# A change to a kernel

A Trainium2 kernel in raw Bass. Each change is traced through the code before it is run; then its result is given, and at the end why.

## The inputs

The reference program's inputs, by name, type and shape:

~~~text
L0_attn_x: float32 [16, 256, 128]
L0_attn_Wq: float32 [1024, 128]
L0_attn_Wk: float32 [256, 128]
L0_attn_Wv: float32 [256, 128]
L0_attn_Wo: float32 [128, 1024]
L0_attn_qA: float32 [8, 128]
L0_attn_qB: float32 [1024, 8]
L0_attn_kA: float32 [8, 128]
L0_attn_kB: float32 [256, 8]
L0_attn_vA: float32 [8, 128]
L0_attn_vB: float32 [256, 8]
L0_attn_oA: float32 [8, 1024]
L0_attn_oB: float32 [128, 8]
L0_ffn_router_w: float32 [8, 128]
L0_ffn_router_b: float32 [8]
L0_ffn_lang_w: float32 [4, 128]
L0_ffn_lang_b: float32 [4]
L0_ffn_w1: float32 [8, 128, 512]
L0_ffn_b1: float32 [8, 512]
L0_ffn_w2: float32 [8, 512, 128]
L0_ffn_b2: float32 [8, 128]
L1_attn_W_qkv: float32 [128, 384]
L1_attn_b_qkv: float32 [384]
L1_attn_W_out: float32 [128, 128]
L1_attn_b_out: float32 [128]
L1_ffn_gw: float32 [128, 32]
L1_ffn_gb: float32 [32]
L1_ffn_w1: float32 [32, 128, 64]
L1_ffn_b1: float32 [32, 64]
L1_ffn_w3: float32 [32, 128, 64]
L1_ffn_b3: float32 [32, 64]
L1_ffn_w2: float32 [32, 64, 128]
L1_ffn_b2: float32 [32, 128]
L1_ffn_sw1: float32 [128, 128]
L1_ffn_sb1: float32 [128]
L1_ffn_sw3: float32 [128, 128]
L1_ffn_sb3: float32 [128]
L1_ffn_sw2: float32 [128, 128]
L1_ffn_sb2: float32 [128]
~~~

## The kernel

This version passes the check below. Parts that the changes do not touch are left out, as marked.

~~~python
from contextlib import ExitStack
import numpy as np
import concourse.bass as bass
from concourse import mybir
F32 = mybir.dt.float32
F32R = mybir.dt.float32r
U32 = mybir.dt.uint32
I32 = mybir.dt.int32
ACT = mybir.ActivationFunctionType
ALU = mybir.AluOpType
AX_X = mybir.AxisListType.X
P = 128
NB, S, D = 16, 256, 128
T = S // P
NQ, NKV, HD = 16, 4, 64
HALF = HD // 2
RANK = 8
LORA_SCALE = 16 / RANK
E0, H0, NLANG = 8, 512, 4
C0 = E0 * H0 // P
NH1, HD1, PAD1 = 16, 8, 32
G1 = NH1 * PAD1 // P
# ... lines 23 to 26 left out
LN_EPS = 1e-5
THETA = 10000.0
FILLS0, FILLS1 = [0, 1, 3, 5, 7, 9, 11], [12, 13, 14, 15]
QKV_ORDER = [(0, 2), (1, 2), (0, 0), (1, 0), (0, 1), (1, 1)]
B_ROUTE0, B_GATE1, B_QKV1, B_OUT1 = 0, 12, 44, 428
B_ALL = B_OUT1 + D
class Chain:
    def __init__(self, eng, sem):
        self.eng, self.sem, self.n = eng, sem, 0
    def link(self, ins):
        self.n += 1
        ins.then_inc(self.sem, 1)
        self.eng.wait_ge(self.sem, self.n)
def transformer_layers(nc, a, out):
    with ExitStack() as ctx:
        def sb(name, shape, dt=F32):
            return ctx.enter_context(nc.sbuf_tensor(name, shape, dt))
# ... lines 44 to 57 left out
        rope = sb("rope", [P, T, 4, HALF])
        ident = sb("ident", [P, P])
        iota = sb("iota", [P, E1])
        x_in = sb("x_in", [P, T, D])
        xres_x, xres_y = sb("xres_x", [P, T, D]), sb("xres_y", [P, T, D])
        y_out = sb("y_out", [P, T, D])
        stats, mv, rstd = sb("stats", [P, T, 6]), sb("mv", [P, T, 2]), sb("rstd", [P, T])
        var, newton = sb("var", [P, T]), sb("newton", [P, T])
        xn = sb("xn", [P, 2, T, D])
        xT = sb("xT", [P, S])
        xT_h, xT_l = sb("xT_h", [P, 3, S], F32R), sb("xT_l", [P, 3, S], F32R)
        q_stk = sb("q_stk", [P, T, NQ, 2 * HD])
        k_stk = sb("k_stk", [P, T, NKV, 2, 2 * HD])
        v0 = sb("v0", [P, T, NKV, HD])
        qT = sb("qT", [P, NQ, S], F32R)
        kT = sb("kT", [P, NKV, 2, S], F32R)
        nmax = sb("nmax", [P, 4, T])
        psums = sb("psums", [P, 4, T])
        rsums = sb("rsums", [P, 4, T])
        prob = sb("prob", [P, 3, T, S])
        probT = sb("probT", [P, 3, 2, S])
        hT = sb("hT", [P, 8, S])
        aT = hT
# ... lines 81 to 101 left out
        bank = [ctx.enter_context(nc.psum_tensor(f"bank{i}", [P, 512], F32)) for i in range(8)]
        w_loaded = ctx.enter_context(nc.semaphore("w_loaded"))
        wqkv0_loaded = ctx.enter_context(nc.semaphore("wqkv0_loaded"))
        stage_loaded = ctx.enter_context(nc.semaphore("stage_loaded"))
        stage_split = ctx.enter_context(nc.semaphore("stage_split"))
        zeroed = ctx.enter_context(nc.semaphore("zeroed"))
        lora_ready = ctx.enter_context(nc.semaphore("lora_ready"))
        lora_used = ctx.enter_context(nc.semaphore("lora_used"))
        setup_dve = ctx.enter_context(nc.semaphore("setup_dve"))
        y_stored = ctx.enter_context(nc.semaphore("y_stored"))
        spread_loaded = ctx.enter_context(nc.semaphore("spread_loaded"))
        sems = []
        def signal(name):
            sems.append(ctx.enter_context(nc.semaphore(name)))
            return sems[-1]
        x_loaded = signal("x_loaded")
        x_taken = signal("x_taken")
        y_free = signal("y_free")
# ... lines 120 to 132 left out
        qkv1_ready = signal("qkv1_ready")
        stacked1 = signal("stacked1")
        turned = signal("turned")
        turned_out = signal("turned_out")
        head_turned = signal("head_turned")
        head_turned_out = signal("head_turned_out")
        scores_psum = signal("scores_psum")
        max_ready = signal("max_ready")
        exp_ready = signal("exp_ready")
        rsum_ready = signal("rsum_ready")
        prob_ready = signal("prob_ready")
        probT_psum = signal("probT_psum")
        probT_ready = signal("probT_ready")
        heads_done = signal("heads_done")
        aT0_ready = signal("aT0_ready")
# ... lines 148 to 182 left out
        with nc.Block(no_gpsimd_drain=True) as block:
            @block.sync
            def _(sp):
                sp.dma_start(stage3[:, 0:NQKV0], a["wqkv0"]).then_inc(wqkv0_loaded, 16)
                for n, (_, _, src, st) in enumerate(splits):
                    if n >= 1:
                        sp.wait_ge(stage_split, n)
                    sp.dma_start(st[:, 0:src.shape[1]], src).then_inc(stage_loaded, 16)
            @block.scalar
            def _(act):
                for dst, src in loads:
                    act.dma_start(dst, src).then_inc(w_loaded, 16)
                act.dma_start(x_in[:, :, :], a["x"][0]).then_inc(w_loaded, 16)
                act.dma_start(bias[:, :], a["bias"].partition_broadcast(P)).then_inc(w_loaded, 16)
                act.dma_start(wo0[:, :, :], a["wo0"]).then_inc(w_loaded, 16)
                act.wait_ge(zeroed, 5)
                act.dma_start(b2_0[0:E0, :], a["b2_0"]).then_inc(w_loaded, 16)
                act.dma_start(b2_1[0:2 * E1 + 1, :], a["b2_1"]).then_inc(w_loaded, 16)
                act.wait_ge(w_loaded, 16 * n_loads)
            @block.gpsimd
            def _(pool):
                pool.memset(b2_0[:, :], 0.0).then_inc(zeroed, 1)
                pool.memset(b2_1[:, :], 0.0).then_inc(zeroed, 1)
                pool.memset(cw0[:, :, :], 0.0).then_inc(zeroed, 1)
                pool.memset(cw1[:, :, :], 0.0).then_inc(zeroed, 1)
                pool.memset(qkv1[:, :, 3 * D:], 0.0).then_inc(zeroed, 1)
            @block.tensor
            def _(pe):
                pe.wait_ge(w_loaded, 16 * n_loads)
                for j in range(3):
                    c = 512 * j
                    if j < 2:
                        mm = pe.matmul(bank[j][:, :], lora_a[:, 0:D], lora_b[:, c:c + 512], start=True, stop=True)
                    else:
                        pe.matmul(bank[2][:, 0:256], lora_a[:, D:2 * D], lora_b[:, c:c + 256], start=True, stop=True)
                        mm = pe.matmul(bank[2][:, 256:512], lora_a[:, 2 * D:3 * D], lora_b[:, c + 256:c + 512],
                                       start=True, stop=True)
                    mm.then_inc(lora_ready, 1)
                for j in range(NQ // 2):
                    c = 3 * D + j * P
                    mm = pe.matmul(bank[3 + j // 4][:, (j % 4) * D:(j % 4 + 1) * D], lora_a[:, c:c + P],
                                   lora_b[:, NQKV0:NQKV0 + D], start=True, stop=True)
                mm.then_inc(lora_ready, 1)
            @block.vector
            def _(dve):
                own = Chain(dve, setup_dve)
                dve.wait_ge(wqkv0_loaded, 16)
                wq = stage3[:, 0:NQKV0]
                for j in range(3):
                    dve.wait_ge(lora_ready, j + 1)
                    c = slice(512 * j, 512 * (j + 1))
                    own.link(dve.scalar_tensor_tensor(out=wq[:, c], in0=bank[j][:, :], scalar=LORA_SCALE,
                                                      in1=wq[:, c], op0=ALU.mult, op1=ALU.add))
                own.link(dve.tensor_copy(wqkv0_h[:, :], wq))
                own.link(dve.tensor_tensor(wqkv0_l[:, :], wq, wqkv0_h[:, :].bitcast(F32), ALU.subtract))
                dve.wait_ge(lora_ready, 4)
                dve.wait_ge(w_loaded, 16 * n_loads)
                for j in range(2):
                    w = wo0[:, 4 * j:4 * j + 4, :].rearrange("p c d -> p (c d)")
                    own.link(dve.scalar_tensor_tensor(out=w, in0=bank[3 + j][:, :], scalar=LORA_SCALE,
                                                      in1=w, op0=ALU.mult, op1=ALU.add))
                for n, (high, low, src, st) in enumerate(splits):
                    dve.wait_ge(stage_loaded, 16 * (n + 1))
                    raw = st[:, 0:src.shape[1]]
                    own.link(dve.tensor_copy(high, raw))
                    if low is not None:
                        own.link(dve.tensor_tensor(low, raw, high.bitcast(F32), ALU.subtract))
                    dve.sem_inc(stage_split, 1)
                dve.wait_ge(zeroed, 5)
                own.link(dve.memset(cw1[:, :, 2 * E1:2 * E1 + 1], 1.0))
        nc.sync.sem_inc(y_stored, 16)
        def one_turn(x_on, y_on, q_on, x_next=None, y_of=None):
            heads = [(0, h) for h in range(NQ) if x_on] + [(1, h) for h in range(NH1) if y_on]
            first1 = NQ if x_on else 0
            turned_base = NQ // 2 - 1 if x_on else 0
            def s_bank(h):
                return bank[(0, 1, 7)[h % 3]]
            def fill_bank(n):
                return bank[2 + n if not x_on else 6]
            with nc.Block(no_gpsimd_drain=True) as block:
                @block.sync
                def _(sp):
                    if x_on:
                        sp.wait_ge(x_taken, 1)
                        sp.dma_start(x_in[:, :, :], a["x"][bass.ds(sp.snap(x_next), 1)].rearrange("a p t d -> p (a t) d"))\
                            .then_inc(x_loaded, 16)
                    if y_on:
                        sp.wait_ge(y_stored, y_of * 16 + 16)
                        sp.sem_inc(y_free, 1)
                        sp.wait_ge(y_ready, 1)
                        sp.dma_start(out[bass.ds(sp.snap(y_of), 1)].rearrange("a p t d -> p (a t) d"), y_out[:, :, :])\
                            .then_inc(y_stored, 16)
                    if x_on:
                        sp.wait_ge(x_loaded, 16)
                @block.tensor
                def _(pe):
                    def turn_xn(s, dst):
                        for t in range(T):
                            pe.wait_ge(normed[s], t + 1)
                            tr = pe.transpose(dst[:, t * P:(t + 1) * P], xn[:, s % 2, t, :], ident[:, :])
                        tr.then_inc(xT_psum[s], 1)
                    def three(dst, lh, ll, rh, rl):
                        pe.matmul(dst, lh, rl, start=True, stop=False)
                        pe.matmul(dst, ll, rh, start=False, stop=False)
                        return pe.matmul(dst, lh, rh, start=False, stop=True)
                    def fill(n, blocks):
                        if x_on and n >= 1:
                            pe.wait_ge(turned_out, n)
                        for j, block_in in enumerate(blocks):
                            tr = pe.transpose(fill_bank(n)[:, j * P:(j + 1) * P], block_in, ident[:, :])
                        tr.then_inc(turned, 1)
                    def fill_q0(pair):
                        fill(pair - 1, [q_stk[:, t, 2 * pair + j, :] for j in range(2) for t in range(T)])
                    def fill_1(n):
                        stk, g = (k_stk1, q_stk1)[n // 2], n % 2 * 2
                        pe.wait_ge(stacked1, T)
                        fill(turned_base + n, [stk[:, t, 4 * (g + j):4 * (g + j) + 4, :].rearrange("p h c -> p (h c)")
                                               for j in range(2) for t in range(T)])
                    def scores0(h, dst):
                        if h >= 2:
                            pe.wait_ge(turned_out, h // 2)
                        kv = h // (NQ // NKV)
                        for t in range(T):
                            q = qT[:, h, t * P:(t + 1) * P]
                            pe.matmul(dst[:, t * S:(t + 1) * S], q, kT[:, kv, 1, :], start=True, stop=False)
                            mm = pe.matmul(dst[:, t * S:(t + 1) * S], q, kT[:, kv, 0, :], start=False, stop=True)
                        return mm
                    def outputs0(h, slot):
                        dst = bank[4 + h // 2 % 2][HD * (h % 2):HD * (h % 2 + 1), 0:S]
                        if h % 2 == 0 and h >= 4:
                            pe.wait_ge(aT0_ready, h // 2 - 1)
                        for k in range(2):
                            mm = pe.matmul(dst, v0[:, k, h // (NQ // NKV), :], probT[:, slot, k, :],
                                           start=(k == 0), stop=(k == 1))
                        return mm
                    def project0():
                        pe.wait_ge(turned_out, turned_base + (4 if y_on else 0))
                        pe.wait_ge(aT0_ready, NQ // 2)
                        for t in range(T):
                            for j in range(NQ // 2):
                                mm = pe.matmul(bank[6][:, t * D:(t + 1) * D], aT[:, j, t * P:(t + 1) * P],
                                               wo0[:, j, :], start=(j == 0), stop=(j == NQ // 2 - 1))
                        mm.then_inc(attn0_psum, 1)
                    def scores1(h, dst):
                        pe.wait_ge(turned_out, turned_base + 2 + h // 8 + 1)
                        rows = slice(PAD1 * (h % 4), PAD1 * (h % 4 + 1))
                        for t in range(T):
                            mm = pe.matmul(dst[:, t * S:(t + 1) * S], qT[rows, h // 4, t * P:(t + 1) * P],
                                           kT[rows, h // 8, h // 4 % 2, :], start=True, stop=True)
                        return mm
                    def outputs1(h, slot):
                        g, j = h // 4, h % 4
                        dst = bank[4 + g % 2][PAD1 * j:PAD1 * (j + 1), 0:S]
                        if j == 0 and g < 2 and x_on:
                            pe.wait_ge(aT0_ready, NQ // 2 - 1 + g)
                        if j == 0 and g >= 2:
                            pe.wait_ge(aT1_ready, g - 1)
# ... lines 340 to 343 left out
                    def router0(i):
# ... lines 345 to 348 left out
                        if i == 11:
# ... lines 350 to 353 left out
                            mm.then_inc(logits0_psum, 1)
                    if y_on and not x_on:
                        for n in range(4):
                            fill_1(n)
                    for i in range(len(heads) + 4 if heads else 0):
                        if x_on and i in FILLS0:
                            fill_q0(FILLS0.index(i) + 1)
                        if x_on and y_on and i in FILLS1:
                            fill_1(FILLS1.index(i))
                        if i < len(heads):
                            layer, h = heads[i]
                            if i >= 3:
                                pe.wait_ge(exp_ready, 2 * (i - 2))
                            (scores0, scores1)[layer](h, s_bank(i)).then_inc(scores_psum, 1)
                        if 2 <= i < len(heads) + 2:
                            n = i - 2
                            pe.wait_ge(prob_ready, 2 * (n + 1))
                            if n >= 2:
                                pe.wait_ge(probT_ready, n - 1)
                            for t in range(T):
                                for k in range(2):
                                    c = k * S + t * P
                                    tr = pe.transpose(bank[2 + n % 2][:, c:c + P],
                                                      prob[:, n % 3, t, k * P:(k + 1) * P], ident[:, :])
                            tr.then_inc(probT_psum, 1)
                        if i >= 4:
                            layer, h = heads[i - 4]
                            pe.wait_ge(probT_ready, i - 3)
                            (outputs0, outputs1)[layer](h, (i - 4) % 3).then_inc(heads_done, 1)
                        if x_on and y_on and i >= NQ:
                            router0(i - NQ)
                    if x_on and not y_on:
                        for i in range(NH1):
                            router0(i)
                    def project1():
# ... lines 389 to 415 left out
                    def turn_cw(cw, ready, psum):
                        pe.wait_ge(ready, 1)
                        for t in range(T):
                            tr = pe.transpose(bank[7][:, t * P:(t + 1) * P], cw[:, t, :], ident[:, :])
                        tr.then_inc(psum, 1)
                    if x_on:
                        for e in range(E0):
# ... lines 423 to 479 left out
                    def beside1(n):
# ... lines 481 to 505 left out
                        if q_on and n >= 5:
                            for m in ([n - 5] if n < 8 else [3, 4]):
# ... lines 508 to 517 left out
                                for j, block_in in enumerate(blocks):
                                    tr = pe.transpose(bank[7][:, j * P:(j + 1) * P], block_in, ident[:, :])
                                tr.then_inc(head_turned, 1)
                    if y_on:
                        up1(0)
# ... lines 523 to 526 left out
                        pe.wait_ge(cwT1_ready, 1)
                        pe.wait_ge(spread_loaded, y_of * 16 + 16)
                        spread1(1)
                        beside1(1)
# ... lines 531 to 539 left out
                        mm.then_inc(down1_done, 1)
                    else:
                        for n in range(9):
                            beside1(n)
                @block.scalar
                def _(act):
                    def exps(h):
                        act.wait_ge(max_ready, h + 1)
                        if h >= 3:
                            act.wait_ge(probT_psum, h - 2)
                        if h >= 4:
                            act.wait_ge(rsum_ready, h - 3)
                        for t in range(T):
                            act.activation(prob[:, h % 3, t, :], s_bank(h)[:, t * S:(t + 1) * S], ACT.Exp,
                                           bias=nmax[:, h % 4, t:t + 1],
                                           accum_out=psums[:, h % 4, t:t + 1]).then_inc(exp_ready, 1)
                    def copy_probT(h):
                        act.wait_ge(probT_psum, h + 1)
                        if h >= 3:
                            act.wait_ge(heads_done, h - 2)
                        act.activation(probT[:, h % 3, :, :].rearrange("p k s -> p (k s)"), bank[2 + h % 2][:, :],
                                       ACT.Copy).then_inc(probT_ready, 1)
                    def route_exp0(n):
                        act.wait_ge(route_in0, n + 1)
                        z = gate_z[:, :, 0:(NLANG, E0)[n]]
                        act.activation(z, z, ACT.Exp).then_inc(route_exp, 1)
                    for i in range(len(heads) + 5 if heads else 0):
                        if i < len(heads):
                            exps(i)
                        if 2 <= i < len(heads) + 2:
                            copy_probT(i - 2)
                        if x_on and 5 <= i < NQ + 5 and i % 2 == 1:
                            j = (i - 5) // 2
                            act.wait_ge(heads_done, 2 * j + 2)
                            act.activation(aT[:, j, :], bank[4 + j % 2][:, 0:S], ACT.Copy).then_inc(aT0_ready, 1)
                        i1 = i - first1
                        if y_on and i1 >= 8 and i1 % 4 == 0:
                            g = i1 // 4 - 2
                            act.wait_ge(heads_done, first1 + 4 * g + 4)
                            if x_on and g == 0:
                                act.wait_ge(attn0_psum, 1)
                            act.activation(aT[:, G1 + g, :], bank[4 + g % 2][:, 0:S], ACT.Copy,
                                           scale=float(1 / np.sqrt(D))).then_inc(aT1_ready, 1)
                        if x_on and y_on and i1 in (13, 15):
                            route_exp0((i1 - 13) // 2)
                    if x_on and not y_on:
                        route_exp0(0)
                        route_exp0(1)
                    if x_on:
                        for c in range(C0):
# ... lines 590 to 596 left out
                            if c == 15 and y_on:
                                act.wait_ge(route_in1, 1)
                                act.activation(gate_z[:, :, :], gate_z[:, :, :], ACT.Exp).then_inc(route_exp1, 1)
                    elif y_on:
                        act.wait_ge(route_in1, 1)
                        act.activation(gate_z[:, :, :], gate_z[:, :, :], ACT.Exp).then_inc(route_exp1, 1)
                    def silus(n):
                        for k in ([0] if n == 0 else [2 * n - 1, 2 * n]):
# ... lines 605 to 611 left out
                    def high_parts(m):
                        t, j = QKV_ORDER[m]
                        if j == 2:
                            act.wait_ge(rotating, m + 1)
                            act.activation(v0[:, t, :, :].rearrange("p h d -> p (h d)"), bank[5][:, 256:512],
                                           ACT.Copy).then_inc(v0_ready, 1)
                        act.wait_ge(rotated, m + 1)
                        if j == 2:
# ... lines 620 to 641 left out
                @block.gpsimd
                def _(pool):
                    if y_on:
                        pool.tensor_copy(xres_y[:, :, :], xres_x[:, :, :]).then_inc(handed, 1)
                        pool.wait_ge(attn1_psum, 1)
                        pool.dma_start(spread, a["spread"]).then_inc(spread_loaded, 16)
                    if q_on:
                        for m, (t, j) in enumerate(QKV_ORDER):
                            many = 8 if j < 2 else NKV
                            n = many * HD
                            xc = ra[:, 0:n].rearrange("p (h a d) -> p h a d", a=2, d=HALF)
                            xs = rb[:, 0:n].rearrange("p (h a d) -> p h a d", a=2, d=HALF)
                            o = ro[:, 0:n].rearrange("p (h a d) -> p h a d", a=2, d=HALF)
                            pool.wait_ge(rotating, m + 1)
                            if m >= 1:
                                pool.wait_ge(stacked0, m)
                            pool.tensor_tensor(o[:, :, 0, :], xc[:, :, 0, :], xs[:, :, 1, :], ALU.subtract)\
                                .then_inc(rotated_half, 1)
                            pool.tensor_tensor(o[:, :, 1, :], xs[:, :, 0, :], xc[:, :, 1, :], ALU.add)\
                                .then_inc(rotated, 1)
                            pool.wait_ge(rotated_half, m + 1)
                            pool.wait_ge(rotated, m + 1)
                            pool.wait_ge(high_ready, m + 1)
                            o = ro[:, 0:n].rearrange("p (h d) -> p h d", d=HD)
                            if j < 2:
                                stk = q_stk[:, t, 8 * j:8 * j + 8, :]
                                lo = pool.tensor_tensor(stk[:, :, HD:2 * HD].bitcast(F32R), o, stk[:, :, 0:HD],
                                                        ALU.subtract)
                            else:
                                for half in range(2):
                                    lo = pool.tensor_tensor(k_stk[:, t, :, 1, half * HD:(half + 1) * HD].bitcast(F32R),
                                                            o, k_stk[:, t, :, 0, 0:HD], ALU.subtract)
                            lo.then_inc(stacked0, 1)
                @block.vector
                def _(dve):
                    own = Chain(dve, dve_own)
                    link = own.link
                    def norm_stats(src):
                        for t in range(T):
                            link(dve.bn_stats(stats[:, t, :], src[:, t, :]))
# ... lines 682 to 687 left out
                    def norm_newton():
                        for _ in range(3):
                            link(dve.tensor_tensor(newton[:, :], rstd[:, :], rstd[:, :], ALU.mult))
                            link(dve.scalar_tensor_tensor(out=newton[:, :], in0=newton[:, :], scalar=-0.5,
                                                          in1=var[:, :], op0=ALU.mult, op1=ALU.mult))
                            link(dve.scalar_tensor_tensor(out=rstd[:, :], in0=newton[:, :], scalar=1.5,
                                                          in1=rstd[:, :], op0=ALU.add, op1=ALU.mult))
                    def norm_apply(s, src):
                        for t in range(T):
                            dve.tensor_scalar(xn[:, s % 2, t, :], src[:, t, :], mv[:, t, 0:1], rstd[:, t:t + 1],
                                              ALU.subtract, ALU.mult).then_inc(normed[s], 1)
                    def split_xT(s, src, slot, whole):
                        dve.wait_ge(xT_psum[s], 1)
                        if whole:
                            link(dve.tensor_copy(xT[:, :], src[:, 0:S]))
                            src = xT
                        link(dve.tensor_copy(xT_h[:, slot, :], src[:, 0:S]))
                        dve.tensor_tensor(xT_l[:, slot, :], src[:, 0:S], xT_h[:, slot, :].bitcast(F32), ALU.subtract)\
                            .then_inc(xT_ready[s], 1)
                    def softmax_steps(i):
                        if i < len(heads):
                            dve.wait_ge(scores_psum, i + 1)
                            if i >= 4:
                                dve.wait_ge(exp_ready, 2 * (i - 3))
                            dve.tensor_reduce(nmax[:, i % 4, :], s_bank(i)[:, :].rearrange("p (t s) -> p t s", t=T),
                                              AX_X, ALU.max, negate=True).then_inc(max_ready, 1)
                        if i >= 1:
                            h = i - 1
                            dve.wait_ge(exp_ready, 2 * (h + 1))
                            dve.reciprocal(rsums[:, h % 4, :], psums[:, h % 4, :]).then_inc(rsum_ready, 1)
                            dve.wait_ge(rsum_ready, h + 1)
                            for t in range(T):
                                dve.tensor_scalar(prob[:, h % 3, t, :], prob[:, h % 3, t, :],
                                                  rsums[:, h % 4, t:t + 1], None, ALU.mult)\
                                    .then_inc(prob_ready, 1)
                    def stack1(i):
                        if i >= 8:
                            return
                        part = [slice(HD1 * n, HD1 * (n + 1)) for n in range(4)]
                        t, n = i // 4, i % 4
                        q = qkv1[:, t, 0:D].rearrange("p (h e) -> p h e", e=HD1)
                        k = qkv1[:, t, D:2 * D].rearrange("p (h e) -> p h e", e=HD1)
                        qs, ks = q_stk1[:, t, :, :], k_stk1[:, t, :, :]
                        if n == 0:
                            for p in (0, 2):
                                link(dve.tensor_copy(qs[:, :, part[p]].bitcast(F32R), q))
                        if n == 1:
                            for p in (1, 3):
                                link(dve.tensor_tensor(qs[:, :, part[p]].bitcast(F32R), q, qs[:, :, part[0]],
                                                       ALU.subtract))
                        if n == 2:
                            for p in (0, 1):
                                link(dve.tensor_copy(ks[:, :, part[p]].bitcast(F32R), k))
                        if n == 3:
                            for p in (2, 3):
                                link(dve.tensor_tensor(ks[:, :, part[p]].bitcast(F32R), k, ks[:, :, part[0]],
                                                       ALU.subtract))
                            dve.sem_inc(stacked1, 1)
                    def g(k, n):
                        return gate_t[:, k, :, 0:n]
                    def sc(k):
                        return gate_s[:, k, :]
                    def wide(v, n):
                        return v.unsqueeze(2).to_broadcast([P, T, n])
# ... lines 752 to 767 left out
                    def route0(i):
                        if i == 6:
                            dve.wait_ge(attn0_psum, 1)
                            if y_on:
                                dve.wait_ge(handed, 1)
                            link(dve.tensor_tensor(xres_x[:, :, :], bank[6][:, 0:S].rearrange("p (t d) -> p t d", t=T),
                                                   x_in[:, :, :], ALU.add))
                            dve.sem_inc(x_taken, 1)
                            norm_stats(xres_x)
                        if i == 7:
                            norm_newton()
                            norm_apply(1, xres_x)
                        if i == 9:
                            split_xT(1, bank[6], 0, True)
                        if i == 11:
                            dve.wait_ge(logits0_psum, 1)
                            nr = NLANG + E0
                            b_route = bias[:, B_ROUTE0:B_ROUTE0 + nr].unsqueeze(1).to_broadcast([P, T, nr])
                            link(dve.tensor_tensor(g(0, nr), bank[6][:, 0:T * nr].rearrange("p (t n) -> p t n", t=T),
                                                   b_route, ALU.add))
                            softmax_in(g(0, NLANG), NLANG)
                            dve.sem_inc(route_in0, 1)
                        if i == 13:
                            dve.wait_ge(route_exp, 1)
                            softmax_out(NLANG, g(1, NLANG))
                            link(dve.tensor_tensor(g(2, NLANG - 1), g(1, NLANG - 1), gate_t[:, 1, :, 1:NLANG], ALU.add))
                            link(dve.tensor_copy(gate_t[:, 2, :, NLANG - 1:NLANG], gate_t[:, 1, :, NLANG - 1:NLANG]))
                        if i == 14:
                            for r in range(E0 // NLANG):
                                link(dve.scalar_tensor_tensor(out=gate_t[:, 3, :, r * NLANG:(r + 1) * NLANG],
                                                              in0=g(2, NLANG), scalar=0.1,
                                                              in1=gate_t[:, 0, :, (r + 1) * NLANG:(r + 2) * NLANG],
                                                              op0=ALU.mult, op1=ALU.add))
                            softmax_in(g(3, E0), E0)
                            dve.sem_inc(route_in0, 1)
                        if i == 16:
                            dve.wait_ge(route_exp, 2)
                            softmax_out(E0, g(4, E0))
                            top(0, g(4, E0), E0)
                            link(dve.tensor_tensor(sc(3), top8[:, 0, :, 0], top8[:, 0, :, 1], ALU.add))
                            link(dve.reciprocal(sc(4), sc(3)))
                            for k in range(2):
                                link(dve.tensor_tensor(sc(5 + k), top8[:, 0, :, k], sc(4), ALU.mult))
                                hit(g(5 + k, E0), 0, k, E0)
                                link(dve.tensor_tensor(g(7 + k, E0), g(5 + k, E0), wide(sc(5 + k), E0), ALU.mult))
                            link(dve.tensor_tensor(cw0[:, :, 0:E0], g(7, E0), g(8, E0), ALU.add))
                            dve.sem_inc(cw0_ready, 1)
                    def copy_turned(n, dst):
                        dve.wait_ge(turned, n + 1)
                        dve.tensor_copy(dst.rearrange("p a s -> p (a s)"), fill_bank(n)[:, :])\
                            .then_inc(turned_out, 1)
                    def copy_turned1(n):
                        g = n % 2 * 2
                        if x_on:
                            dve.wait_ge(scores_psum, NQ // 2)
                        copy_turned(turned_base + n, kT[:, n, :, :] if n < 2 else qT[:, g:g + 2, :])
                    if y_on and not x_on:
                        for i in range(8):
                            stack1(i)
                        for n in range(4):
                            copy_turned1(n)
                    for i in range(len(heads) + 1 if heads else 0):
                        if x_on and i in FILLS0:
                            n = FILLS0.index(i)
                            copy_turned(n, qT[:, 2 * n + 2:2 * n + 4, :])
                        softmax_steps(i)
                        if x_on and y_on and i in FILLS1:
                            copy_turned1(FILLS1.index(i))
                        if x_on and y_on:
                            stack1(i)
                            route0(i - NQ)
                    if x_on and not y_on:
                        for i in range(NH1 + 1):
                            route0(i)
                    def gate1(e):
                        if e == 0:
                            dve.wait_ge(attn1_psum, 1)
                            dve.wait_ge(handed, 1)
                            link(dve.tensor_tensor(xres_y[:, :, :], bank[6][:, 0:S].rearrange("p (t d) -> p t d", t=T),
                                                   xres_y[:, :, :], ALU.add))
                            link(dve.tensor_tensor(xres_y[:, :, :], xres_y[:, :, :],
                                                   bias[:, B_OUT1:B_OUT1 + D].unsqueeze(1).to_broadcast([P, T, D]),
# ... lines 850 to 948 left out
                    def weigh(n):
                        dve.wait_ge(spread_psum, n)
                        dve.wait_ge(gated_ready, 2 * n + 1)
                        if n >= 4:
                            dve.wait_ge(down1_done, n - 3)
                        dve.tensor_tensor(hT[:, 2 * (n % 4):2 * (n % 4) + 2, :], gated[:, n % 2, :, :],
                                          bank[4][:, :].rearrange("p (c s) -> p c s", c=2), ALU.mult)\
                            .then_inc(hid1_ready, 1)
# ... lines 957 to 1000 left out
                            weigh(n)
                        beside1(n)
                    if y_on:
                        dve.wait_ge(y_free, 1)
                        dve.wait_ge(down1_done, 10)
                        dve.tensor_tensor(y_out[:, :, :], bank[6][:, 0:S].rearrange("p (t d) -> p t d", t=T),
                                          xres_y[:, :, :], ALU.add).then_inc(y_ready, 1)
            nc.all_engine_barrier(sems_to_clear=range(sems[0].num, sems[-1].num + 1))
        one_turn(x_on=False, y_on=False, q_on=True)
        one_turn(x_on=True, y_on=False, q_on=True, x_next=1)
        with nc.Fori(1, NB) as b:
            one_turn(x_on=True, y_on=True, q_on=True, x_next=(b + 1) % NB, y_of=b - 1)
        one_turn(x_on=False, y_on=True, q_on=False, y_of=NB - 1)
        nc.sync.wait_ge(y_stored, 16 * (NB + 1))
def laid_out(i):
    f = np.float32
# ... lines 1017 to 1038 left out
    return {
# ... lines 1040 to 1062 left out
        "iota": np.tile(np.arange(E1, dtype=f), (P, 1)),
        "spread": spread.reshape(P, -1),
    }
def kernel(**inputs):
# ... lines 1067 to 1070 left out
    for name, v in laid_out({k: np.asarray(v) for k, v in inputs.items()}).items():
        arrays[f"in_{name}"] = np.ascontiguousarray(v)
        aps[name] = nc.dram_tensor(f"in_{name}", v.shape, F32, kind="ExternalInput").ap()
    out = nc.dram_tensor("out", (NB, P, T, D), F32, kind="ExternalOutput").ap()
# ... lines 1075 to 1078 left out
~~~

## The check

Each version is built for the chip and then run in the instruction-level simulator with its race detector on. The run must end, and the outputs must be finite and agree with the reference within bounds. A version can fail by a data race, a semaphore race, a deadlock, NaN or inf, wrong values, a read of memory that it has not written, or a refusal by the build. The simulator fills memory that was never written with NaN and refuses most reads of bytes that still belong to an earlier tile.

## Change 1, to the kernel above

~~~diff
--- before.py
+++ after.py
@@ -60,10 +60,9 @@
         iota = sb("iota", [P, E1])
         x_in = sb("x_in", [P, T, D])
         xres_x, xres_y = sb("xres_x", [P, T, D]), sb("xres_y", [P, T, D])
-        y_out = sb("y_out", [P, T, D])
         stats, mv, rstd = sb("stats", [P, T, 6]), sb("mv", [P, T, 2]), sb("rstd", [P, T])
         var, newton = sb("var", [P, T]), sb("newton", [P, T])
-        xn = sb("xn", [P, 2, T, D])
+        xn = sb("xn", [P, T, D])
         xT = sb("xT", [P, S])
         xT_h, xT_l = sb("xT_h", [P, 3, S], F32R), sb("xT_l", [P, 3, S], F32R)
         q_stk = sb("q_stk", [P, T, NQ, 2 * HD])
@@ -74,7 +73,7 @@
         nmax = sb("nmax", [P, 4, T])
         psums = sb("psums", [P, 4, T])
         rsums = sb("rsums", [P, 4, T])
-        prob = sb("prob", [P, 3, T, S])
+        prob = sb("prob", [P, 4, T, S])
         probT = sb("probT", [P, 3, 2, S])
         hT = sb("hT", [P, 8, S])
         aT = hT
@@ -134,6 +133,8 @@
         stacked1 = signal("stacked1")
         turned = signal("turned")
         turned_out = signal("turned_out")
+        turned1 = signal("turned1")
+        turned1_out = signal("turned1_out")
         head_turned = signal("head_turned")
         head_turned_out = signal("head_turned_out")
         scores_psum = signal("scores_psum")
@@ -254,23 +255,21 @@
         def one_turn(x_on, y_on, q_on, x_next=None, y_of=None):
             heads = [(0, h) for h in range(NQ) if x_on] + [(1, h) for h in range(NH1) if y_on]
             first1 = NQ if x_on else 0
-            turned_base = NQ // 2 - 1 if x_on else 0
             def s_bank(h):
                 return bank[(0, 1, 7)[h % 3]]
-            def fill_bank(n):
-                return bank[2 + n if not x_on else 6]
             with nc.Block(no_gpsimd_drain=True) as block:
                 @block.sync
                 def _(sp):
+                    if y_on:
+                        sp.wait_ge(y_stored, y_of * 16 + 16)
+                        sp.sem_inc(y_free, 1)
                     if x_on:
                         sp.wait_ge(x_taken, 1)
                         sp.dma_start(x_in[:, :, :], a["x"][bass.ds(sp.snap(x_next), 1)].rearrange("a p t d -> p (a t) d"))\
                             .then_inc(x_loaded, 16)
                     if y_on:
-                        sp.wait_ge(y_stored, y_of * 16 + 16)
-                        sp.sem_inc(y_free, 1)
                         sp.wait_ge(y_ready, 1)
-                        sp.dma_start(out[bass.ds(sp.snap(y_of), 1)].rearrange("a p t d -> p (a t) d"), y_out[:, :, :])\
+                        sp.dma_start(out[bass.ds(sp.snap(y_of), 1)].rearrange("a p t d -> p (a t) d"), xres_y[:, :, :])\
                             .then_inc(y_stored, 16)
                     if x_on:
                         sp.wait_ge(x_loaded, 16)
@@ -279,25 +278,30 @@
                     def turn_xn(s, dst):
                         for t in range(T):
                             pe.wait_ge(normed[s], t + 1)
-                            tr = pe.transpose(dst[:, t * P:(t + 1) * P], xn[:, s % 2, t, :], ident[:, :])
+                            tr = pe.transpose(dst[:, t * P:(t + 1) * P], xn[:, t, :], ident[:, :])
                         tr.then_inc(xT_psum[s], 1)
                     def three(dst, lh, ll, rh, rl):
                         pe.matmul(dst, lh, rl, start=True, stop=False)
                         pe.matmul(dst, ll, rh, start=False, stop=False)
                         return pe.matmul(dst, lh, rh, start=False, stop=True)
-                    def fill(n, blocks):
-                        if x_on and n >= 1:
+                    def fill(blocks):
+                        for j, block_in in enumerate(blocks):
+                            tr = pe.transpose(bank[6][:, j * P:(j + 1) * P], block_in, ident[:, :])
+                        return tr
+                    def fill_q0(n):
+                        if n >= 1:
                             pe.wait_ge(turned_out, n)
-                        for j, block_in in enumerate(blocks):
-                            tr = pe.transpose(fill_bank(n)[:, j * P:(j + 1) * P], block_in, ident[:, :])
-                        tr.then_inc(turned, 1)
-                    def fill_q0(pair):
-                        fill(pair - 1, [q_stk[:, t, 2 * pair + j, :] for j in range(2) for t in range(T)])
+                        fill([q_stk[:, t, 2 * n + 2 + j, :] for j in range(2) for t in range(T)]).then_inc(turned, 1)
                     def fill_1(n):
                         stk, g = (k_stk1, q_stk1)[n // 2], n % 2 * 2
-                        pe.wait_ge(stacked1, T)
-                        fill(turned_base + n, [stk[:, t, 4 * (g + j):4 * (g + j) + 4, :].rearrange("p h c -> p (h c)")
-                                               for j in range(2) for t in range(T)])
+                        if n == 0:
+                            pe.wait_ge(stacked1, T)
+                            if x_on:
+                                pe.wait_ge(turned_out, len(FILLS0))
+                        else:
+                            pe.wait_ge(turned1_out, n)
+                        fill([stk[:, t, 4 * (g + j):4 * (g + j) + 4, :].rearrange("p h c -> p (h c)")
+                              for j in range(2) for t in range(T)]).then_inc(turned1, 1)
                     def scores0(h, dst):
                         if h >= 2:
                             pe.wait_ge(turned_out, h // 2)
@@ -316,7 +320,9 @@
                                            start=(k == 0), stop=(k == 1))
                         return mm
                     def project0():
-                        pe.wait_ge(turned_out, turned_base + (4 if y_on else 0))
+                        pe.wait_ge(turned_out, len(FILLS0))
+                        if y_on:
+                            pe.wait_ge(turned1_out, 4)
                         pe.wait_ge(aT0_ready, NQ // 2)
                         for t in range(T):
                             for j in range(NQ // 2):
@@ -324,7 +330,7 @@
                                                wo0[:, j, :], start=(j == 0), stop=(j == NQ // 2 - 1))
                         mm.then_inc(attn0_psum, 1)
                     def scores1(h, dst):
-                        pe.wait_ge(turned_out, turned_base + 2 + h // 8 + 1)
+                        pe.wait_ge(turned1_out, 2 + h // 8 + 1)
                         rows = slice(PAD1 * (h % 4), PAD1 * (h % 4 + 1))
                         for t in range(T):
                             mm = pe.matmul(dst[:, t * S:(t + 1) * S], qT[rows, h // 4, t * P:(t + 1) * P],
@@ -355,9 +361,9 @@
                     if y_on and not x_on:
                         for n in range(4):
                             fill_1(n)
-                    for i in range(len(heads) + 4 if heads else 0):
+                    for i in range(len(heads) + 5 if heads else 0):
                         if x_on and i in FILLS0:
-                            fill_q0(FILLS0.index(i) + 1)
+                            fill_q0(FILLS0.index(i))
                         if x_on and y_on and i in FILLS1:
                             fill_1(FILLS1.index(i))
                         if i < len(heads):
@@ -365,8 +371,8 @@
                             if i >= 3:
                                 pe.wait_ge(exp_ready, 2 * (i - 2))
                             (scores0, scores1)[layer](h, s_bank(i)).then_inc(scores_psum, 1)
-                        if 2 <= i < len(heads) + 2:
-                            n = i - 2
+                        if 3 <= i < len(heads) + 3:
+                            n = i - 3
                             pe.wait_ge(prob_ready, 2 * (n + 1))
                             if n >= 2:
                                 pe.wait_ge(probT_ready, n - 1)
@@ -374,12 +380,12 @@
                                 for k in range(2):
                                     c = k * S + t * P
                                     tr = pe.transpose(bank[2 + n % 2][:, c:c + P],
-                                                      prob[:, n % 3, t, k * P:(k + 1) * P], ident[:, :])
+                                                      prob[:, n % 4, t, k * P:(k + 1) * P], ident[:, :])
                             tr.then_inc(probT_psum, 1)
-                        if i >= 4:
-                            layer, h = heads[i - 4]
-                            pe.wait_ge(probT_ready, i - 3)
-                            (outputs0, outputs1)[layer](h, (i - 4) % 3).then_inc(heads_done, 1)
+                        if i >= 5:
+                            layer, h = heads[i - 5]
+                            pe.wait_ge(probT_ready, i - 4)
+                            (outputs0, outputs1)[layer](h, (i - 5) % 3).then_inc(heads_done, 1)
                         if x_on and y_on and i >= NQ:
                             router0(i - NQ)
                     if x_on and not y_on:
@@ -545,12 +551,12 @@
                 def _(act):
                     def exps(h):
                         act.wait_ge(max_ready, h + 1)
-                        if h >= 3:
-                            act.wait_ge(probT_psum, h - 2)
+                        if h >= 4:
+                            act.wait_ge(probT_psum, h - 3)
                         if h >= 4:
                             act.wait_ge(rsum_ready, h - 3)
                         for t in range(T):
-                            act.activation(prob[:, h % 3, t, :], s_bank(h)[:, t * S:(t + 1) * S], ACT.Exp,
+                            act.activation(prob[:, h % 4, t, :], s_bank(h)[:, t * S:(t + 1) * S], ACT.Exp,
                                            bias=nmax[:, h % 4, t:t + 1],
                                            accum_out=psums[:, h % 4, t:t + 1]).then_inc(exp_ready, 1)
                     def copy_probT(h):
@@ -559,21 +565,28 @@
                             act.wait_ge(heads_done, h - 2)
                         act.activation(probT[:, h % 3, :, :].rearrange("p k s -> p (k s)"), bank[2 + h % 2][:, :],
                                        ACT.Copy).then_inc(probT_ready, 1)
+                    def copy_turned(n, dst):
+                        act.wait_ge(turned, n + 1)
+                        act.activation(dst.rearrange("p a s -> p (a s)"), bank[6][:, :], ACT.Copy)\
+                            .then_inc(turned_out, 1)
                     def route_exp0(n):
                         act.wait_ge(route_in0, n + 1)
                         z = gate_z[:, :, 0:(NLANG, E0)[n]]
                         act.activation(z, z, ACT.Exp).then_inc(route_exp, 1)
-                    for i in range(len(heads) + 5 if heads else 0):
+                    for i in range(len(heads) + 6 if heads else 0):
+                        if x_on and i in FILLS0:
+                            n = FILLS0.index(i)
+                            copy_turned(n, qT[:, 2 * n + 2:2 * n + 4, :])
                         if i < len(heads):
                             exps(i)
-                        if 2 <= i < len(heads) + 2:
-                            copy_probT(i - 2)
-                        if x_on and 5 <= i < NQ + 5 and i % 2 == 1:
-                            j = (i - 5) // 2
+                        if 3 <= i < len(heads) + 3:
+                            copy_probT(i - 3)
+                        if x_on and 6 <= i < NQ + 6 and i % 2 == 0:
+                            j = (i - 6) // 2
                             act.wait_ge(heads_done, 2 * j + 2)
                             act.activation(aT[:, j, :], bank[4 + j % 2][:, 0:S], ACT.Copy).then_inc(aT0_ready, 1)
                         i1 = i - first1
-                        if y_on and i1 >= 8 and i1 % 4 == 0:
+                        if y_on and i1 >= 9 and i1 % 4 == 1:
                             g = i1 // 4 - 2
                             act.wait_ge(heads_done, first1 + 4 * g + 4)
                             if x_on and g == 0:
@@ -642,6 +655,7 @@
                 @block.gpsimd
                 def _(pool):
                     if y_on:
+                        pool.wait_ge(y_free, 1)
                         pool.tensor_copy(xres_y[:, :, :], xres_x[:, :, :]).then_inc(handed, 1)
                         pool.wait_ge(attn1_psum, 1)
                         pool.dma_start(spread, a["spread"]).then_inc(spread_loaded, 16)
@@ -694,7 +708,7 @@
                                                           in1=rstd[:, :], op0=ALU.add, op1=ALU.mult))
                     def norm_apply(s, src):
                         for t in range(T):
-                            dve.tensor_scalar(xn[:, s % 2, t, :], src[:, t, :], mv[:, t, 0:1], rstd[:, t:t + 1],
+                            dve.tensor_scalar(xn[:, t, :], src[:, t, :], mv[:, t, 0:1], rstd[:, t:t + 1],
                                               ALU.subtract, ALU.mult).then_inc(normed[s], 1)
                     def split_xT(s, src, slot, whole):
                         dve.wait_ge(xT_psum[s], 1)
@@ -705,19 +719,21 @@
                         dve.tensor_tensor(xT_l[:, slot, :], src[:, 0:S], xT_h[:, slot, :].bitcast(F32), ALU.subtract)\
                             .then_inc(xT_ready[s], 1)
                     def softmax_steps(i):
+                        if i >= 2:
+                            h = i - 2
+                            dve.wait_ge(exp_ready, 2 * (h + 1))
+                            dve.reciprocal(rsums[:, h % 4, :], psums[:, h % 4, :]).then_inc(rsum_ready, 1)
                         if i < len(heads):
                             dve.wait_ge(scores_psum, i + 1)
                             if i >= 4:
                                 dve.wait_ge(exp_ready, 2 * (i - 3))
                             dve.tensor_reduce(nmax[:, i % 4, :], s_bank(i)[:, :].rearrange("p (t s) -> p t s", t=T),
                                               AX_X, ALU.max, negate=True).then_inc(max_ready, 1)
-                        if i >= 1:
-                            h = i - 1
-                            dve.wait_ge(exp_ready, 2 * (h + 1))
-                            dve.reciprocal(rsums[:, h % 4, :], psums[:, h % 4, :]).then_inc(rsum_ready, 1)
+                        if i >= 2:
+                            h = i - 2
                             dve.wait_ge(rsum_ready, h + 1)
                             for t in range(T):
-                                dve.tensor_scalar(prob[:, h % 3, t, :], prob[:, h % 3, t, :],
+                                dve.tensor_scalar(prob[:, h % 4, t, :], prob[:, h % 4, t, :],
                                                   rsums[:, h % 4, t:t + 1], None, ALU.mult)\
                                     .then_inc(prob_ready, 1)
                     def stack1(i):
@@ -812,24 +828,19 @@
                                 link(dve.tensor_tensor(g(7 + k, E0), g(5 + k, E0), wide(sc(5 + k), E0), ALU.mult))
                             link(dve.tensor_tensor(cw0[:, :, 0:E0], g(7, E0), g(8, E0), ALU.add))
                             dve.sem_inc(cw0_ready, 1)
-                    def copy_turned(n, dst):
-                        dve.wait_ge(turned, n + 1)
-                        dve.tensor_copy(dst.rearrange("p a s -> p (a s)"), fill_bank(n)[:, :])\
-                            .then_inc(turned_out, 1)
                     def copy_turned1(n):
                         g = n % 2 * 2
+                        dve.wait_ge(turned1, n + 1)
                         if x_on:
                             dve.wait_ge(scores_psum, NQ // 2)
-                        copy_turned(turned_base + n, kT[:, n, :, :] if n < 2 else qT[:, g:g + 2, :])
+                        dst = kT[:, n, :, :] if n < 2 else qT[:, g:g + 2, :]
+                        dve.tensor_copy(dst.rearrange("p a s -> p (a s)"), bank[6][:, :]).then_inc(turned1_out, 1)
                     if y_on and not x_on:
                         for i in range(8):
                             stack1(i)
                         for n in range(4):
                             copy_turned1(n)
-                    for i in range(len(heads) + 1 if heads else 0):
-                        if x_on and i in FILLS0:
-                            n = FILLS0.index(i)
-                            copy_turned(n, qT[:, 2 * n + 2:2 * n + 4, :])
+                    for i in range(len(heads) + 2 if heads else 0):
                         softmax_steps(i)
                         if x_on and y_on and i in FILLS1:
                             copy_turned1(FILLS1.index(i))
@@ -837,7 +848,7 @@
                             stack1(i)
                             route0(i - NQ)
                     if x_on and not y_on:
-                        for i in range(NH1 + 1):
+                        for i in range(NH1 + 2):
                             route0(i)
                     def gate1(e):
                         if e == 0:
@@ -1001,9 +1012,8 @@
                             weigh(n)
                         beside1(n)
                     if y_on:
-                        dve.wait_ge(y_free, 1)
                         dve.wait_ge(down1_done, 10)
-                        dve.tensor_tensor(y_out[:, :, :], bank[6][:, 0:S].rearrange("p (t d) -> p t d", t=T),
+                        dve.tensor_tensor(xres_y[:, :, :], bank[6][:, 0:S].rearrange("p (t d) -> p t d", t=T),
                                           xres_y[:, :, :], ALU.add).then_inc(y_ready, 1)
             nc.all_engine_barrier(sems_to_clear=range(sems[0].num, sems[-1].num + 1))
         one_turn(x_on=False, y_on=False, q_on=True)
~~~

### Trace

1. The diff, hunk by hunk.
 - `y_out` goes, `xn` loses its slot dimension, and `prob` grows from 3 to 4 slots.
 - New semaphores are `turned1` and `turned1_out`. `turned_base` and `fill_bank` go.
 - SP: the `y_stored` wait and the `y_free` increment move to the front. The store reads `xres_y`.
 - PE: `turn_xn` reads the one `xn`. All fills go to `bank[6]`. `project0` and `scores1` wait on the new names. Transposes move from i-2 to i-3 and outputs from i-4 to i-5.
 - ACT: `prob` slot is h%4. `copy_turned` (layer 0) arrives from DVE. `copy_probT` is at i-3, the `aT` copies at even i from 6, and layer 1's at i1 = 9, 13, 17, 21.
 - Pool: waits `y_free` before copying into `xres_y`.
 - DVE: softmax is split into i and i-2, `copy_turned1` uses the new semaphores, and the last add is in place.

2. Space and names. `y_out` is 2·128·4 = 1024 bytes per partition, the dropped `xn` half is 1024, and the added `prob` slot is 2·256·4 = 2048. The net is zero. The new semaphores come from `signal`, so they lie in the range that the barrier clears.

3. Can Pool overwrite `xres_y` while the previous store still reads it? SP runs `sp.wait_ge(y_stored, y_of * 16 + 16)`. At y_of=0 it needs 16, given by `nc.sync.sem_inc(y_stored, 16)`. The store makes 32, which y_of=1 waits for. Each store adds 16, so only a finished store lets SP raise `y_free`, and `pool.wait_ge(y_free, 1)` precedes the copy. Closed.

4. Does the new Pool wait make a cycle? `route0(6)` waits `handed`, then raises `x_taken`. SP would have blocked on `x_taken` before raising `y_free` in the old order, but the moved lines now come first, so the chain is `y_stored` → `y_free` → `handed` → `x_taken`. No cycle. `xres_x` is still rewritten only after `handed`.

5. The last DVE add reads and writes `xres_y` elementwise, then raises `y_ready`, which the store awaits. The pointwise overlap is exact. Pool's write is ordered by `handed` in `gate1(0)`. DVE's dropped `y_free` wait protected `y_out`, which no longer exists.

6. `prob` slots. `exps(4)` writes slot 0, last read by the transposes of head 0; it waits `probT_psum` ≥ 1. `exps(h)` needs head h-4, count h-3, as written. `psums` slot h%4 needs `rsum_ready` ≥ h-3, also as written. `nmax` slot i%4 waits `exp_ready` 2(i-3), which covers head i-4. PE transposes `prob[:, n % 4]` and DVE scales `h % 4`, the same index.

7. Score banks. Scores i overwrite the bank of head i-3 after `exp_ready` 2(i-2), and that exp followed the DVE max. `probT` slot h%3 waits `heads_done` h-2, head h-3. Bank 2+n%2 waits `probT_ready` n-1, head n-2. All hold at the new distances because the counts go by head.

8. DVE's rewritten `softmax_steps`. At i=2 it takes `exp_ready` 2, the reciprocal of head 0, the max of head 2, then `rsum_ready` 1 and the scaling. The Trainium skill says DVE's drain does not make a same-engine read-after-write safe; the kept `dve.wait_ge(rsum_ready, h + 1)` does. The loop bound +2 reaches i=33, so head 31 is scaled.

9. Lockstep for deadlock. At PE i, the transposes need head i-3 scaled, done at DVE step i-1. DVE step i needs scores i, issued before them, and exps i-2. `copy_probT(i-3)` at ACT i needs the transposes at PE i. Outputs at PE i need `copy_probT(i-5)` at ACT i-2. `copy_turned` at ACT i needs the fill, first in PE i. No backward edge. Ends: PE bound +5 gives i=36, head 31; ACT +6 gives i=37.

10. Layer 0 fills. n=0 at i=0 writes qT heads 2, 3; head 2 waits `turned_out` 1. n=6 at i=11 serves heads 14, 15, and head 14 waits 7. PE fill n waits `turned_out` n, so ACT has finished with bank 6. ACT may read PSUM and write SBUF, and `qT` is F32R as its operand dtype.

11. Fill handover to DVE. `fill_1(0)` waits `stacked1` 2 and `turned_out` 7, since `len(FILLS0)` is 7. Then `fill_1(n)` waits `turned1_out` n. DVE's copy waits `turned1` n+1 and, with x on, `scores_psum` 8. Eight heads cover kT slots 0 and 1 and qT 0 to 3, so the overwritten operands are spent. `project0` waits 7 and 4 before bank 6.

12. The y-only turn formerly used banks 2 to 5 without waits. Now bank 6 is shared: PE fill 1 needs DVE copy 0, which needs fill 0, and DVE has finished `stack1` first. No cycle. `scores1` waits `turned1_out` 3, then 4, matching the old 2 + h//8 + 1.

13. `aT`. j=7 is copied at ACT i=20 after `heads_done` 16; head 15's output is at PE i=20. Head 4's output at PE i=9 needs `aT0_ready` 1, from ACT i=6. Layer 1: g=0 at ACT i=25 needs `heads_done` 20, given at PE i=24, plus `attn0_psum`. g=3 at i=37 is within the loop. Head 24 at PE i=29 needs `aT1_ready` 1, from ACT 25.

14. Could `project0` now come too early? Its place in `router0` is left out. Placed at i=4 to 7 (PE 20 to 23), its waits are met; an earlier place would block. DVE consumes it in `route0(6)`, at DVE 22, so nothing printed forces an earlier place.

15. Routing. `route0(11)` at DVE 27 lets ACT 29 run the exp, which `route0(13)` at DVE 29 awaits; ACT's waits there need PE 29 and DVE 28. The second pair is DVE 30, ACT 31, DVE 32. No cycle.

16. Does one `xn` suffice? `norm_apply(1)` at DVE 23 is followed by `split_xT(1)` at 25, which waits `xT_psum`, so PE's reads end before any later DVE norm. The order for s = 0, 2 and 3 lies in left-out code (`norm_next`, `beside1`, `gate1`). If each split precedes the next apply, it is safe; this is not visible.

17. `q_stk` rewrites: DVE no longer waits `turned`, but it waits later PE results such as `attn0_psum`, after `project0`'s `turned_out` wait. Closed.

18. Weighing: no printed line yields a fault. The riskiest new access is Pool's write to `xres_y` against the outgoing store, closed by `pool.wait_ge(y_free, 1)`. What remains is the unseen order of the norms over one `xn`, and the unseen place of `project0`. The forecast is a pass.

Verdict before the run: it passes the check (chance of passing: 82 in 100).

### Result

The version passed the check.

## Why change 1 passed

A near version deadlocked:

~~~text
DeadlockException: Deadlock detected!
simulate(): machine quiescent with 7 timeline(s) still parked — deadlock:
  Core 0: SP waits for DVE, DVE waits for PL, PL waits for SP.
  The program has branches, so an instruction said to be still to come may never run.
  Core 0: SP is stuck at I-5157 (FusedRegOps, just before kernel.py:265): x_taken (Sem111) is 0 and must be >= 1. DVE I-3523 (EventSemaphore, just before kernel.py:694) would add 1, but comes 1 instruction after I-3521, where DVE is stuck.
[cut]
~~~

From that version to this one:

~~~diff
--- before.py
+++ after.py
@@ -261,4 +261,7 @@
                 @block.sync
                 def _(sp):
+                    if y_on:
+                        sp.wait_ge(y_stored, y_of * 16 + 16)
+                        sp.sem_inc(y_free, 1)
                     if x_on:
                         sp.wait_ge(x_taken, 1)
@@ -266,6 +269,4 @@
                             .then_inc(x_loaded, 16)
                     if y_on:
-                        sp.wait_ge(y_stored, y_of * 16 + 16)
-                        sp.sem_inc(y_free, 1)
                         sp.wait_ge(y_ready, 1)
                         sp.dma_start(out[bass.ds(sp.snap(y_of), 1)].rearrange("a p t d -> p (a t) d"), xres_y[:, :, :])\
~~~

The likeliest break is the new wait `pool.wait_ge(y_free, 1)`. In a turn with both `x_on` and `y_on`, Pool copies `xres_x` into `xres_y` only after `y_free`, then raises `handed`. DVE's `route0(6)` runs `dve.wait_ge(handed, 1)` before `dve.sem_inc(x_taken, 1)`.

SP must therefore raise `y_free` before it stops at `sp.wait_ge(x_taken, 1)`. The moved pair `sp.wait_ge(y_stored, y_of * 16 + 16)` and `sp.sem_inc(y_free, 1)` does that. It depends only on the earlier store or, at `y_of=0`, on the initial `nc.sync.sem_inc(y_stored, 16)`.

In the near version the pair stood after the `x_taken` wait. Its message says "SP waits for DVE, DVE waits for PL, PL waits for SP". SP is stuck at I-5157 with `x_taken` 0, and DVE at I-3521, one instruction before its increment I-3523 would be reached. The printed part does not name the semaphores of DVE and Pool; likely they are `handed` and `y_free`.

The rule comes from the code's waits: an engine must not wait for a result that depends on its own later increment. The old kernel had the late order safely, because Pool's copy did not wait for `y_free`; only DVE's last add into `y_out` did.

The early wait also keeps Pool off `xres_y` until the previous store has finished, as the full increment shows.

On a chip. No chip run of this version is shown, and a pass in the simulator leaves that open.

The trace in hindsight. Step 4 decided it, with the right cycle and the line that breaks it; step 3 shows why `y_free` is safe to trust.

Step 12 is false in "without waits": the old `fill_1` ran `pe.wait_ge(stacked1, T)`; only the `turned_out` wait was absent there.

Step 15 is false in "ACT's waits there need PE 29 and DVE 28": `exps(29)` waits `max_ready` 30, which `softmax_steps(29)` gives at DVE 29. That precedes `route0(13)` in the same trip, so no cycle follows.

Steps 14 and 16 rested on left-out code, and step 17 on partly unseen ordering before the `q_stk` writes. The pass settles for the simulator the doubts over `project0`'s place and the single `xn`.

To carry over. When a buffer merge makes an early producer wait for a release signal that another queue raises, check that this queue raises it before any wait that depends on that producer's result.
